# A change to a kernel

A Trainium2 kernel in raw Bass. Each change is traced through the code before it is run; then its result is given, and at the end why.

## The inputs

From the reference program:

~~~python
kernel_name = 'mk_xattn_ffn_d1_seqx_r4_51124d'
_drawn_inputs = setup_inputs
def setup_inputs(seed: int=0):
    np.random.seed(seed)
    _w = jnp.asarray
    def _rec_inputs():
        import jax
        import jax.numpy as jnp
        _rk = jax.random.key(seed)
        x = 7.22e-05 + 1 * jax.random.normal(jax.random.fold_in(_rk, 1), (2, 1024, 256), jnp.float32)
        _lenS = 1024 - jax.random.randint(jax.random.fold_in(_rk, 7), (2,), 0, max(1, 1024 // 4) + 1, jnp.int32)
        _lenS2 = 77 - jax.random.randint(jax.random.fold_in(_rk, 8), (2,), 0, max(1, 77 // 4) + 1, jnp.int32)
        _ctx_1024P = jax.random.normal(jax.random.fold_in(_rk, 11), (2, 16, 256), jnp.float32)
        _ctx_1024c = jax.random.dirichlet(jax.random.fold_in(_rk, 511), 0.3 * jnp.ones((16,), jnp.float32), (2, 77))
        _ctx_1024t = jnp.einsum('bsk,bkd->bsd', _ctx_1024c, _ctx_1024P)
        _ctx_1024t = _ctx_1024t * jax.lax.rsqrt(jnp.mean(jnp.square(_ctx_1024t)) + 1e-12) * 0.953939
        ctx_1024 = 4.13588e-05 + 0.999923 * (_ctx_1024t + 0.3 * jax.random.normal(jax.random.fold_in(_rk, 611), (2, 77, 256), jnp.float32))
        return (x, ctx_1024)
    x, ctx_1024 = _rec_inputs()
    def _L0_xattn_setup():
        import jax, jax.numpy as jnp
        import numpy as np
        N_HEAD = 16
        key = jax.random.key(seed)
        ks = jax.random.split(key, 5)
        b, l, d = (4, 512, 256)
        dh = d // N_HEAD
        return {'q': jax.random.normal(ks[0], (b, l, d), dtype=jnp.float32), 'kv': jax.random.normal(ks[1], (b, l, d), dtype=jnp.float32), 'Wq': jax.random.normal(ks[2], (d, d), dtype=jnp.float32) * 0.02, 'Wkv': jax.random.normal(ks[3], (2 * dh, d), dtype=jnp.float32) * 0.02, 'Wc': jax.random.normal(ks[4], (d, d), dtype=jnp.float32) * 0.02}
    _L0_xattn_all = _L0_xattn_setup()
    _L0_xattn_in = {k: v for k, v in _L0_xattn_all.items() if k in ('Wq', 'Wkv', 'Wc')}
    del _L0_xattn_all
    def _L0_ffn_setup():
        import jax, jax.numpy as jnp
        import numpy as np
        HIDDEN = 256
        INTER = 512
        NUM_EXPERTS = 8
        TOPK = 2
        STD = 0.02
        key = jax.random.key(seed)
        k1, k2, k3, k4 = jax.random.split(key, 4)
        return {'hidden_states': jax.random.normal(k1, (1, 512, HIDDEN), dtype=jnp.float32), 'w1': jax.random.normal(k2, (NUM_EXPERTS, 2 * INTER, HIDDEN), dtype=jnp.float32) * STD, 'w2': jax.random.normal(k3, (NUM_EXPERTS, HIDDEN, INTER), dtype=jnp.float32) * STD, 'router_w': jax.random.normal(k4, (NUM_EXPERTS, HIDDEN), dtype=jnp.float32) * STD}
    _L0_ffn_all = _L0_ffn_setup()
    _L0_ffn_in = {k: v for k, v in _L0_ffn_all.items() if k in ('w1', 'w2', 'router_w')}
    del _L0_ffn_all
    return {'x': x, 'ctx_1024': ctx_1024, 'L0_xattn_Wq': _L0_xattn_in['Wq'], 'L0_xattn_Wkv': _L0_xattn_in['Wkv'], 'L0_xattn_Wc': _L0_xattn_in['Wc'], 'L0_ffn_w1': _L0_ffn_in['w1'], 'L0_ffn_w2': _L0_ffn_in['w2'], 'L0_ffn_router_w': _L0_ffn_in['router_w']}
def setup_inputs(seed=0):
    import zlib
    import numpy as np
    out = dict(_drawn_inputs(seed))
    spreads = {}
    factors = {'L0_xattn_Wq': 8.0, 'L0_ffn_w1': 8.0, 'L0_ffn_w2': 8.0, 'L0_ffn_router_w': 8.0}
    for name, (base, spread) in spreads.items():
        noise = np.random.default_rng([zlib.crc32(name.encode()), seed]).standard_normal(out[name].shape)
        drawn = base * np.exp(spread * noise) if base else spread * noise
        out[name] = jnp.asarray(drawn.astype(out[name].dtype))
    for name, factor in factors.items():
        out[name] = (out[name] * factor).astype(out[name].dtype)
    return out
~~~

## The kernel

This version passes the check below. Parts that the changes do not touch are left out, as marked.

~~~python
import math
from contextlib import ExitStack
import concourse.bass as bass
from concourse import mybir
F32 = mybir.dt.float32
F32R = mybir.dt.float32r
F16 = mybir.dt.float16
BF16 = mybir.dt.bfloat16
I32 = mybir.dt.int32
U32 = mybir.dt.uint32
ALU = mybir.AluOpType
ACT = mybir.ActivationFunctionType
AX = mybir.AxisListType
ds = bass.ds
P = 128
D = 256
DC = D // P
B = 2
S = 1024
T = B * S // P
HT = 4
QW = HT * P
NH = T // HT
# ... lines 24 to 29 stand in the diff
SX = NK + 8
RW = D + 8
E = 8
FI = 512
FC = FI // P
BLK = 2 * S * B // P + E - 1
GR = 4
EARLY = 2 * 2 * QW // P - E + 1
LATE = BLK - EARLY
# ... lines 39 to 43 left out
EC = WC1 + WC2
NC = E * EC
# ... lines 46 to 49 left out
assert DH ** -0.5 == SCALE and NC % LR == 0 and T * E == P
STEPS = 4
SLOTS = 2 * STEPS
# ... lines 53 to 75 stand in the diff
    lows = nc.dram_tensor("lows", [NC, P, CW], BF16).ap()
    with ExitStack() as ctx:
        def sb(name, shape, dt=F32):
            return ctx.enter_context(nc.sbuf_tensor(name, shape, dt))
        def sem(name):
            return ctx.enter_context(nc.semaphore(name))
        ps = ctx.enter_context(nc.psum_tensor("ps", [P, 8, 512], F32))
# ... lines 83 to 96 left out
        ident = sb("ident", [P, P])
        tri = sb("tri", [P, P], BF16)
        ones = sb("ones", [P, P], BF16)
        sel = sb("sel", [P, H], F32R)
        slot4 = sb("slot4", [P, HT])
        X = sb("X", [P, T, D])
# ... lines 103 to 110 left out
        vc = sb("vc", [NK, B, 32])
# ... lines 112 to 129 left out
        pT = sb("pT", [P, 8, QW])
        uT = sb("uT", [P, 2, QW])
        rden = sb("rden", [P, HT, 4])
        oT = sb("oT", [P, HT, DC, P])
# ... lines 134 to 142 left out
        ef = sb("ef", [P, 2, HT])
        o12 = sb("o12", [P, 2, HT, E])
        pr = sb("pr", [P, 2, HT, E])
        cnt = sb("cnt", [P, HT, E], BF16)
        csum = sb("csum", [P, E])
        runs = sb("runs", [P, NH + 1, E], BF16)
        lm = sb("lm", [P, HT, E])
# ... lines 150 to 160 stand in the diff
        end = sb("end", [P, E])
        full = sb("full", [P, E])
        used = sb("used", [P, E])
        du = sb("du", [P, E])
        pickb = sb("pickb", [P, BLK], F16)
        eb = sb("eb", [P, BLK], I32)
        idx = sb("idx", [P, BLK], U32)
# ... lines 168 to 193 left out
        ebf, first, colb, tokp, idf = (scratch(LATE) for _ in range(5))
        ce = scratch(E * T).rearrange("p (e t) -> p e t", t=T)
# ... lines 196 to 224 left out
        consts = sem("consts")
# ... lines 226 to 259 left out
        ex_ok = sem("ex_ok")
        pv_mm = sem("pv_mm")
        ut_ok = sem("ut_ok")
        tu_mm = sem("tu_mm")
        rd_ok = sem("rd_ok")
        on_ok = sem("on_ok")
        o_tr = sem("o_tr")
        oT_ok = sem("oT_ok")
        wc_mm = sem("wc_mm")
        x2_ok = sem("x2_ok")
        g2_ok = sem("g2_ok")
# ... lines 271 to 288 left out
        sl_ok = sem("sl_ok")
# ... lines 290 to 292 left out
        tot_mm = sem("tot_mm")
# ... lines 294 to 296 left out
        idx_mm = sem("idx_mm")
        idx_ok = sem("idx_ok")
# ... lines 299 to 312 left out
        ob_ok = sem("ob_ok")
# ... lines 314 to 316 left out
        def _(sp):
# ... lines 318 to 351 left out
            def outer_lows(g):
                sp.wait_ge(pv_mm, NH * STEPS - 1 + g)
# ... lines 354 to 357 left out
            at = [0]
            def keep_until(stop):
                keep_lows(at[0], stop)
                at[0] = stop
# ... lines 362 to 371 left out
            keep_until(high_before(2, 7))
            keep_residual(1)
# ... lines 374 to 383 stand in the diff
            outer_lows(1)
            keep_residual(2)
# ... lines 386 to 389 left out
        def _(pool):
# ... lines 391 to 412 left out
            def splits(start, stop):
                for n in range(start, stop):
                    pool.wait_ge(hi_ok, n + 1)
                    if n >= LR:
                        pool.wait_ge(low_out[n % LR], 16 * (n // LR))
                    for h in range(2):
                        part = slice(2 * h * P, 2 * (h + 1) * P)
                        op = pool.tensor_tensor(low[:, n % LR, part], raw[:, n + 2, part], W[:, n, part].bitcast(F32),
                                                ALU.subtract)
                    op.then_inc(low_ok, 1)
            def deviations(v):
                pool.wait_ge(v2_ok, v + 1)
                pool.tensor_tensor(rs2[:], rs2[:], half[:], ALU.pow).then_inc(rs2_ok, 1)
                pool.tensor_scalar(nm2[:], mv2[:, :, 0], -1.0, None, ALU.mult).then_inc(ng2_ok, 1)
                pool.wait_ge(rs2_ok, v + 1)
                pool.wait_ge(ng2_ok, v + 1)
                pool.tensor_tensor(nm2[:], nm2[:], rs2[:], ALU.mult).then_inc(nm2_ok, 1)
            splits(0, high_before(1, 6))
# ... lines 431 to 437 stand in the diff
                pool.indirect_dma_start(out=xg[:, b % GR, :], out_offset=None,
                                        in_=rows[0:2 * QW, :] if b < EARLY else rows, in_offset=at_rows(b)
                                        ).then_inc(g_in[b % GR], 16)
            pool.wait_ge(idx_ok, 1)
            pool.wait_ge(xn2_ok, 2 * HT)
            pool.wait_ge(x2_out, 16 * 2)
            pool.wait_ge(rows_out, 16 * (2 + 2))
# ... lines 445 to 472 stand in the diff
            act.dma_start(CT, ctxT.rearrange("(c p) n -> p c n", p=P)).then_inc(gt_in, 16)
            act.dma_start(WQ, Wq.rearrange("(c p) n -> p c n", p=P)).then_inc(gt_in, 16)
# ... lines 475 to 491 left out
            act.copy(vv[:], ps[0:NK, 1, 160:160 + B * DH].rearrange("p (b n) -> p b n", b=B)).then_inc(kv_out, 1)
            highs = [0]
            def high(count):
                for _ in range(count):
                    n = highs[0]
                    if n >= NC:
                        return
                    highs[0] += 1
                    if n >= 2:
                        act.wait_ge(low_ok, n - 1)
                    if n % EC == 0:
                        act.wait_ge(raw_in[n // EC], 16)
                    act.copy(W[:, n, :], raw[:, n + 2, :]).then_inc(hi_ok, 1)
# ... lines 505 to 508 left out
            def q_high(u, j):
                act.wait_ge(q_mm, 2 * u + j + 1)
                act.copy(qh[:, u, j, :], ps[:, 4 + j, :]).then_inc(qh_ok, 1)
            def maxima_turned(u):
                act.wait_ge(mx_tr, u + 1)
                act.copy(mT[:], ps[:, 5, :]).then_inc(mT_ok, 1)
            def exps(u, s):
# ... lines 516 to 519 left out
                act.activation(pT[0:NK, 4 * (n % 2):4 * (n % 2) + 4, :], ps[0:NK, 0:4, :], ACT.Exp).then_inc(ex_ok, 1)
            def sums_out(u, s):
                n = u * STEPS + s
# ... lines 523 to 529 stand in the diff
            def weights(v):
                act.wait_ge(lm_ok, v + 1)
# ... lines 532 to 540 left out
            act.copy(WC[:, :, D:RW], ps[:, 2, 16:16 + DC * E].rearrange("p (c e) -> p c e", c=DC)).then_inc(wr_out, 1)
# ... lines 542 to 556 left out
            def x2_normal(v, tiles):
                act.wait_ge(nm2_ok, v + 1)
                act.wait_ge(rows_out, 32 + 16 * v)
                for i in tiles:
                    act.activation(xn2[:, i, :], X[:, v * HT + i, :], ACT.Identity, bias=nm2[:, i:i + 1],
                                   scale=rs2[:, i:i + 1]).then_inc(xn2_ok, 1)
            for u in range(NH - 1):
                for k in range(SLOTS):
# ... lines 565 to 572 left out
                    if u == 2 and k == 1:
                        weights(0)
# ... lines 575 to 593 stand in the diff
            sums_out(3, 3)
            heads_turned(3, 0)
            heads_turned(3, 1)
            def rows_in(b):
                act.wait_ge(gx_tr, b + 1)
                act.copy(x_hi, ps[:, 2, 0:D]).then_inc(xh_ok, 1)
                act.wait_ge(xh_ok, b + 1)
                act.copy(x_b, x_hi.bitcast(F32)).then_inc(xb_ok, 1)
            def result(b, j, first):
# ... lines 603 to 606 left out
                act.activation(ob[:, j, :], ps[:, 4, 0:D], ACT.Copy, scale=xg[:, j, ds(e + D, 1)]).then_inc(ob_ok, 1)
            def step(i, first, last):
                for j in range(GR if not last else BLK - i * GR):
                    b = i * GR + j
                    act.wait_ge(h_mm, b + 1)
                    act.activation(sg, ps[:, 0, :], ACT.Silu).then_inc(sg_ok, 1)
                    if not (last and b == BLK - 1):
                        rows_in(b + 1)
                    if not (first and j == 0):
                        result(b - 1, (j - 1) % GR, first)
                    act.wait_ge(y_tr, b + 1)
# ... lines 618 to 628 stand in the diff
                if i == EARLY // GR:
                    act.wait_ge(eb_ok, 2)
# ... lines 631 to 636 left out
        def _(dve):
            dve.wait_ge(iotas, 5)
            dve.tensor_scalar(ident[:], iota_f[:], iota_p[:, 0:1], None, ALU.is_equal).then_inc(consts, 1)
            dve.memset(ones_f, 1.0).then_inc(consts, 1)
            dve.memset(ones[:], 1.0).then_inc(consts, 1)
            dve.tensor_scalar(tri[:], iota_f[:], iota_p[:, 0:1], None, ALU.is_gt).then_inc(consts, 1)
            dve.tensor_scalar(row_i[:], iota_i[:], 31, None, ALU.bitwise_and).then_inc(consts, 1)
            dve.tensor_scalar(iota_i[:], iota_i[:], 4, 3, ALU.logical_shift_right, ALU.bitwise_and).then_inc(consts, 1)
            dve.wait_ge(consts, 6)
            dve.tensor_tensor(sel[:], row_i[:], iota_f[:, 0:H], ALU.is_equal).then_inc(consts, 1)
            dve.tensor_tensor(slot4[:], iota_i[:, 0:HT], iota_f[:, 0:HT], ALU.is_equal).then_inc(consts, 1)
            def moments(u):
                here = slice(u * HT, (u + 1) * HT)
                dve.wait_ge(x_in[u], 16)
                for t in range(u * HT, (u + 1) * HT):
                    dve.bn_stats(st[:, t, :], X[:, t, :]).then_inc(ln_st, 1)
# ... lines 653 to 703 left out
            def spread(b):
                counted, k1, kx, kp = mask_rows(b)
                dve.tensor_tensor(kb[:, b, 0], kp.unsqueeze(1).broadcast_to([P, HT, NK]),
                                  slot4[:].unsqueeze(2).broadcast_to([P, HT, NK]), ALU.mult).then_inc(kb_ok, 1)
                dve.tensor_scalar(vc[:, b, 0:DH], vv[:, b, :], cc[:, b:b + 1], None, ALU.mult).then_inc(kb_ok, 1)
                dve.tensor_copy(vc[:, b, DH:DH + 1], cc[:, b:b + 1]).then_inc(kb_ok, 1)
# ... lines 710 to 713 left out
            def maxima(u, k):
                t, j = divmod(k, 2)
                at = logit_bank(u * SLOTS + k)
                dve.wait_ge(l1_mm, u * SLOTS + k + 1)
                if u >= 2 and k == 0:
                    dve.wait_ge(mx_tr, u - 1)
                dve.tensor_reduce(mx[:, t, u % 2, j * 8:j * 8 + 8].rearrange("p (r h) -> p r h", r=2),
                                  ps[:, at:at + 2, 0:HT * NK].rearrange("p r (h n) -> p r h n", n=NK),
                                  AX.X, ALU.max, negate=True).then_inc(mx_ok, 1)
            def normalise(u, s):
                n = u * STEPS + s
                j, o = divmod(s, 2)
# ... lines 726 to 732 stand in the diff
                                  uv[:, :, :, 0:DH], rden[:].unsqueeze(3).broadcast_to([P, HT, 4, DH]), ALU.mult
                                  ).then_inc(on_ok, 1)
            def residual(v, i):
# ... lines 736 to 739 left out
                dve.tensor_tensor(X[:, q, :], X[:, q, :], ps[:, WC_AT[v][i], 0:D], ALU.add).then_inc(x2_ok, 1)
                dve.tensor_tensor(g2[:, i, :], ps[:, WC_AT[v][i], D:RW], x0[:, q, :], ALU.add).then_inc(g2_ok, 1)
                dve.wait_ge(x2_ok, q + 1)
                dve.bn_stats(st2[:, i, :], X[:, q, :]).then_inc(st2_ok, 1)
                dve.wait_ge(g2_ok, q + 1)
# ... lines 745 to 750 left out
            def choose(v):
# ... lines 752 to 754 left out
                dve.tensor_scalar(rs2[:], mv2[:, :, 1], EPS, None, ALU.add).then_inc(v2_ok, 1)
                dve.wait_ge(top, TOPS * v + 2 * HT)
                dve.tensor_copy(ef[:], j8[:, :, 0:2].rearrange("p t k -> p k t")).then_inc(top, 1)
# ... lines 758 to 765 left out
                dve.tensor_tensor(cnt[:], o12[:, 0], o12[:, 1], ALU.add).then_inc(cnt_s, 1)
                dve.wait_ge(cnt_s, v + 1)
                dve.tensor_reduce(csum[:], cnt[:].rearrange("p t e -> p e t"), AX.X, ALU.add).then_inc(run_ok, 1)
                dve.wait_ge(run_ok, 2 * v + 1)
                dve.tensor_tensor(runs[:, v + 1, :], runs[:, v, :], csum[:], ALU.add).then_inc(run_ok, 1)
            def scaled(v):
                wide = lambda a: a.unsqueeze(2).broadcast_to([P, HT, E])
                dve.wait_ge(rs2_ok, v + 1)
                dve.tensor_tensor(lm[:], g2[:], v8[:, :, 0:1].broadcast_to([P, HT, E]), ALU.subtract).then_inc(weigh, 1)
                dve.wait_ge(weigh, 4 * v + 1)
                dve.tensor_tensor(lm[:], lm[:], wide(rs2[:]), ALU.mult).then_inc(lm_ok, 1)
            def weighed(v):
                wide = lambda a: a.unsqueeze(2).broadcast_to([P, HT, E])
                dve.wait_ge(exr_ok, v + 1)
                dve.tensor_reduce(sme[:], ex[:], AX.X, ALU.add).then_inc(weigh, 1)
                dve.wait_ge(weigh, 4 * v + 2)
                dve.reciprocal(sme[:], sme[:]).then_inc(weigh, 1)
                dve.tensor_tensor(ex[:], ex[:], cnt[:], ALU.mult).then_inc(weigh, 1)
                dve.wait_ge(weigh, 4 * v + 4)
                dve.wait_ge(rows_out, 32 + 16 * v)
                dve.tensor_tensor(xr[:, :, D:RW], ex[:], wide(sme[:]), ALU.mult).then_inc(rows_ok, 1)
            LINKS = 6
# ... lines 788 to 810 stand in the diff
                columns(v)
            def hots(v, start, stop):
                for n in range(start, stop):
                    i = n % HT
                    dve.tensor_scalar(bval[:, n, :], iota_h[:, :, 0:HC], colf[:, n:n + 1], tok_f[:, v * HT + i:v * HT + i + 1],
                                      ALU.is_equal, ALU.mult).then_inc(hot_ok, 1)
                    dve.tensor_scalar(asel[:, n, :], iota_h[:, :, 0:HC], rmf[:, n:n + 1], None, ALU.is_equal).then_inc(hot_ok, 1)
            def table(v):
                dve.wait_ge(tab_mm, v + 1)
                if v == 0:
                    dve.tensor_copy(tab[:], ps[:, TABLE_AT[v], 320:320 + P]).then_inc(tab_ok, 1)
                else:
                    dve.wait_ge(tab_ok, v)
                    dve.tensor_tensor(tab[:], ps[:, TABLE_AT[v], 320:320 + P], tab[:], ALU.add).then_inc(tab_ok, 1)
            moments(0)
            dve.wait_ge(kv_in, 16)
            dve.tensor_copy(WKR.rearrange("p c (s w) -> p c s w", w=DH),
                            WKV[:, :, 0:DH].unsqueeze(2).broadcast_to([P, DC, P // DH, DH])).then_inc(kv_rep, 1)
# ... lines 829 to 831 left out
            dve.scalar_tensor_tensor(RT[:], ps[:, 2, 0:E].unsqueeze(1).broadcast_to([P, DC, E]), -1.0 / D, RT[:],
                                     ALU.mult, ALU.add).then_inc(rt_ok, 1)
            dve.wait_ge(rt_ok, 1)
            for b in range(B):
                dve.tensor_copy(GT[:, :, b, NK:SX], RT[:]).then_inc(gx_ok, 1)
            moments(2)
# ... lines 838 to 849 stand in the diff
            picks(0)
# ... lines 851 to 870 left out
            def link(ins):
                planned[0] += 1
                ins.then_inc(plan, 1)
                dve.wait_ge(plan, planned[0])
            def wide_e(a, n):
                return a.unsqueeze(1).broadcast_to([P, n, E])
            def find_blocks(ends, n):
                link(dve.tensor_tensor(ebc[:, 0:n], blk_f[:, 0:n].unsqueeze(2).broadcast_to([P, n, E]), wide_e(ends[:], n),
                                       ALU.is_ge))
                link(dve.tensor_reduce(ebf[:, 0:n], ebc[:, 0:n], AX.X, ALU.add))
            def early_blocks():
# ... lines 882 to 888 stand in the diff
                link(dve.tensor_reduce(end[:], cum[:], AX.X, ALU.add))
                find_blocks(end, EARLY)
                dve.tensor_scalar(eb[:, 0:EARLY], ebf[:, 0:EARLY], float(E - 1), None, ALU.min).then_inc(eb_ok, 1)
            def early_columns():
                link(dve.tensor_tensor(ebn[:, 0:EARLY], ebc[:, 0:EARLY], wide_e(full[:], EARLY), ALU.mult))
                link(dve.tensor_reduce(first[:, 0:EARLY], ebn[:, 0:EARLY], AX.X, ALU.add))
                link(dve.tensor_tensor(first[:, 0:EARLY], blk_f[:, 0:EARLY], first[:, 0:EARLY], ALU.subtract))
                link(dve.scalar_tensor_tensor(colb[:, 0:EARLY], ebf[:, 0:EARLY], float(T), first[:, 0:EARLY],
                                              ALU.mult, ALU.add))
# ... lines 898 to 904 stand in the diff
                link(dve.tensor_tensor(used[:], used[:], full[:], ALU.min))
# ... lines 906 to 912 stand in the diff
            def late_ends():
                link(dve.tensor_tensor(cum[:], lt8[:], wide_e(nb[:], E), ALU.mult))
                link(dve.tensor_reduce(end[:], cum[:], AX.X, ALU.add))
                link(dve.tensor_tensor(nb[:], du[:], nb[:], ALU.subtract))
# ... lines 917 to 922 stand in the diff
                link(dve.scalar_tensor_tensor(first, first, used[:, 0:1], blk_f[:, 0:LATE], ALU.add, ALU.add))
                link(dve.scalar_tensor_tensor(colb, ebf, float(T), first, ALU.mult, ALU.add))
                dve.tensor_scalar(pickb[:, EARLY:BLK], colb, iota_p[:, 0:1], None, ALU.is_equal).then_inc(pickb_ok, 1)
            def rows_late():
                dve.wait_ge(idx_mm, 2)
                link(dve.tensor_copy(tokp, ps[:, 7, 456:456 + LATE]))
                link(dve.tensor_scalar(idf, tokp, 0.0, spare[:, 0:1], ALU.is_equal, ALU.mult))
                dve.scalar_tensor_tensor(idx[:, EARLY:BLK], tokp, -1.0, idf, ALU.add, ALU.add).then_inc(idx_ok, 1)
            for u in range(NH - 1):
                v = u - 1
                for k in range(SLOTS):
# ... lines 934 to 963 left out
                    if u == 2 and k == 2:
                        hots(0, 3, 6)
# ... lines 966 to 988 stand in the diff
            def gated(b):
# ... lines 990 to 994 left out
            def step(i, blocks, last):
                for j in range(blocks):
                    b = i * GR + j
                    gated(b)
                    if not (last and j == blocks - 1):
                        rows_low(b + 1)
# ... lines 1001 to 1047 stand in the diff
                between(b)
                y_lows(b)
# ... lines 1050 to 1054 left out
        def _(pe):
# ... lines 1056 to 1122 left out
            def logits(u, k):
# ... lines 1124 to 1127 left out
                at, last = logit_bank(u * SLOTS + k), logit_last(u * SLOTS + k)
# ... lines 1129 to 1153 left out
            def scores_turned(u, s):
# ... lines 1155 to 1158 left out
                if n == 0:
                    pe.wait_ge(xT_ok, 2 * NH)
                    pe.wait_ge(sc_used, NH)
                else:
                    pe.wait_ge(ex_ok, n)
# ... lines 1164 to 1173 left out
            def fill(bank, count, width=4):
                for _ in range(count):
                    pe.matmul(ps[:, bank, 0:width * P].rearrange("p (n q) -> p n q", q=P), ones[:],
# ... lines 1177 to 1198 stand in the diff
                if g == 0 and v + 1 < NH:
                    pe.wait_ge(mT_ok, v + 2)
                if g == 0 and v == 1:
                    pe.wait_ge(sl_ok, 2)
                if g and HEADS_AT[v][0] == HEADS_AT[v][1]:
                    pe.wait_ge(oT_ok, 2 * v + 1)
# ... lines 1205 to 1209 left out
            def combine(v, i):
                pe.wait_ge(oT_ok, 2 * v + 2)
# ... lines 1212 to 1221 stand in the diff
            def ranks(v):
                pe.wait_ge(cnt_s, v + 1)
# ... lines 1224 to 1227 left out
                if v == 1:
                    pe.wait_ge(mx_ok, SLOTS * NH)
                if v >= 2:
                    pe.wait_ge(sl_ok, 2 * v)
# ... lines 1232 to 1240 left out
            def place(v):
                pe.wait_ge(hot_ok, 4 * HT * (v + 1))
                if v == 0:
                    pe.wait_ge(x2_ok, 2 * HT)
                    pe.wait_ge(g2_ok, 2 * HT)
                if v == 1:
                    pe.wait_ge(mx_ok, SLOTS * NH)
                if v >= 2:
                    pe.wait_ge(x2_ok, T)
                    pe.wait_ge(g2_ok, T)
                for n in range(2 * HT):
                    mm = pe.matmul(ps[:, TABLE_AT[v], 320:320 + P], bval[:, n, 0:P], asel[:, n, 0:P], start=(n == 0),
                                   stop=(n == 2 * HT - 1))
                mm.then_inc(tab_mm, 1)
# ... lines 1255 to 1288 left out
            logits(1, 0)
            turn_maxima(0)
# ... lines 1291 to 1304 stand in the diff
                    if k == 7:
                        turn_maxima(u + 1)
# ... lines 1307 to 1326 left out
                    if u >= 1 and k == 4:
                        combine(v, 1)
                    if u >= 1 and k == 5:
# ... lines 1330 to 1369 stand in the diff
                    mm = pe.transpose(ps[:, 2, c * P:(c + 1) * P], xg[:, j, c * P:(c + 1) * P], ident[:])
# ... lines 1371 to 1381 stand in the diff
                                           start=(k == 0 and c == 0), stop=(k == 2 and c == DC - 1))
                mm.then_inc(h_mm, 1)
# ... lines 1384 to 1393 left out
            def turn_y(b):
                pe.wait_ge(y_ok, b + 1)
                for c in range(FC):
                    mm = pe.transpose(ps[:, 3, c * P:(c + 1) * P], yb[:, c * P:(c + 1) * P], ident[:])
# ... lines 1398 to 1404 stand in the diff
                    b = i * GR + j
                    final = last and j == blocks - 1
# ... lines 1407 to 1412 left out
                    e_next = expert(b + 1) if j and not final else None
                    if aside:
                        amid(b)
                    if not (first and j == 0):
                        if not (first and j == 1):
                            pe.wait_ge(ob_ok, b - 1)
                        outer(b - 1, e_last)
                    if j == 0:
# ... lines 1421 to 1459 stand in the diff
            pe.wait_ge(ob_ok, BLK - 1)
            outer(BLK - 1, e)
# ... lines 1462 to 1488 left out
~~~

## The check

Each version is built for the chip and then run in the instruction-level simulator with its race detector on. The run must end, and the outputs must be finite and agree with the reference within bounds. A version can fail by a data race, a semaphore race, a deadlock, NaN or inf, wrong values, a read of memory that it has not written, or a refusal by the build. The simulator fills memory that was never written with NaN and refuses most reads of bytes that still belong to an earlier tile.

## Change 1, to the kernel above

~~~diff
--- before.py
+++ after.py
@@ -24,6 +24,7 @@
 HR = 3
 HC = -(-P // HR)
 HW = HR * HC
+ODD = 3
 NK = 77
 H = 16
 DH = D // H
@@ -53,23 +54,28 @@
 COUNTS = (6, 5)
 RANK_AT = (5, 6, 6, 6)
 TABLE_AT = (5, 7, 7, 5)
+TOTAL_AT = (7, 6)
 HEADS_AT = ((5, 5), (5, 5), (5, 7), (1, 3))
-WC_AT = ((5, 5, 5, 5), (5, 5, 5, 5), (5, 7, 5, 7), (5, 7, 5, 7))
+WC_AT = ((5, 5, 5, 5), (5, 5, 5, 5), (5, 5, 5, 5), (7, 5, 7, 5))
 LEAD = 2
 KB = 8
 CHAIN = 7
-HIGH_HEAD = (0, 0, 2, 0, 3)
-HIGH_SLOT = (2, 2, 2, 2, 2, 1, 1, 1)
+HIGH_HEAD = (0, 0, 2, 3, 4)
+HIGH_SLOT = ((2, 2, 2, 1, 2, 1, 1, 1), (2, 2, 2, 2, 2, 1, 1, 1), (2, 2, 2, 2, 2, 1, 1, 1))
 HIGH_FIRST = sum(HIGH_HEAD)
 def ahead(u, k):
     w, n = divmod(SLOTS * (u + 1) + k + LEAD, SLOTS)
     return (w, n) if w < NH else None
 def logit_bank(n):
     return 0 if n < SLOTS and n % 2 else 6
+def sums_bank(n):
+    return 6 if n >= SLOTS // 2 * (NH - 1) and n % 2 else 4
+def combined_last(n):
+    return max((m + 1 for m in range(n) if WC_AT[m // HT][m % HT] == WC_AT[n // HT][n % HT]), default=0)
 def logit_last(n):
     return max((m for m in range(n) if logit_bank(m) == logit_bank(n)), default=None)
 def high_before(u, k):
-    n = HIGH_FIRST + u * sum(HIGH_SLOT) + sum(HIGH_SLOT[:k])
+    n = HIGH_FIRST + sum(sum(slots) for slots in HIGH_SLOT[:u]) + sum(HIGH_SLOT[u][:k] if k else ())
     return min(NC, n)
 def build(nc, x, ctxT, Wq, WqT, WkvT, Wc, WcT, routerT, w, out):
     rows = nc.dram_tensor("rows", [(T + 1) * P, RW], F32).ap()
@@ -150,11 +156,11 @@
         ex = sb("ex", [P, HT, E])
         base = sb("base", [P, HT, E])
         sme = sb("sme", [P, HT])
-        slot = sb("slot", [P, 2 * HT])
-        sloti = sb("sloti", [P, 2 * HT], I32)
-        bki = sb("bki", [P, 2 * HT], I32)
-        rmi = sb("rmi", [P, 2 * HT], I32)
-        rmf = sb("rmf", [P, 2 * HT])
+        slot = sb("slot", [P, ODD * ODD])
+        sloti = sb("sloti", [P, ODD * ODD], I32)
+        bki = sb("bki", [P, ODD * ODD], I32)
+        rmi = sb("rmi", [P, ODD * ODD], I32)
+        rmf = sb("rmf", [P, ODD * ODD])
         colf = sb("colf", [P, 2 * HT])
         tab = sb("tab", [P, P], F16)
         nb = sb("nb", [P, E])
@@ -374,10 +380,8 @@
             keep_until(high_before(3, 0))
             inner_lows(4)
             inner_lows(5)
-            keep_until(high_before(3, 0) + 1)
             keep_rows(1)
             inner_lows(6)
-            keep_until(high_before(3, 0) + 2)
             inner_lows(7)
             keep_until(NC)
             outer_lows(0)
@@ -431,7 +435,7 @@
             deviations(0)
             splits(high_before(1, 6), high_before(2, 6))
             deviations(1)
-            splits(high_before(2, 6), NC)
+            splits(high_before(2, 6), high_before(3, 0))
             def at_rows(b):
                 return bass.IndirectOffsetOnAxis(ap=idx[:, b:b + 1], axis=0)
             def gather(b):
@@ -445,28 +449,33 @@
             def weights_pow(v):
                 pool.wait_ge(lm_ok, v + 1)
                 pool.tensor_tensor(ex[:], base[:], lm[:], ALU.pow).then_inc(exr_ok, 1)
-            for b in range(GR):
-                gather(b)
-            deviations(2)
-            weights_pow(2)
-            for b in range(GR, BLK + GR):
-                c = b - GR
-                pool.wait_ge(ob_ok, c + 1)
+            def scatter(c):
                 if c >= 1:
                     pool.wait_ge(sc_out, 16 * c)
                 if c == EARLY:
                     pool.wait_ge(x2_out, 16 * NH)
                 pool.indirect_dma_start(out=out[0:2 * QW, :] if c < EARLY else out, out_offset=at_rows(c),
                                         in_=ob[:, c % GR, :], in_offset=None, compute_op=ALU.add).then_inc(sc_out, 16)
+            for b in range(GR):
+                gather(b)
+            splits(high_before(3, 0), NC)
+            deviations(2)
+            weights_pow(2)
+            for b in range(GR, BLK + GR):
+                c = b - GR
+                pool.wait_ge(ob_ok, c + 1)
                 if b == EARLY:
+                    scatter(c)
                     pool.wait_ge(idx_ok, 2)
                     pool.wait_ge(rows_out, 16 * (NH + 2))
                 if b < BLK:
                     gather(b)
-                if b == GR:
+                if b == GR + 3:
+                    weights_pow(3)
+                if b != EARLY:
+                    scatter(c)
+                if b == GR + 1:
                     deviations(NH - 1)
-                if b == GR + 1:
-                    weights_pow(3)
             pool.wait_ge(sc_out, 16 * BLK)
         @block.scalar
         def _(act):
@@ -523,7 +532,7 @@
                 act.wait_ge(pv_mm, n + 1)
                 if n >= 2:
                     act.wait_ge(tu_mm, n - 1)
-                act.copy(uT[:, n % 2, :], ps[:, 4, :]).then_inc(ut_ok, 1)
+                act.copy(uT[:, n % 2, :], ps[:, sums_bank(n), :]).then_inc(ut_ok, 1)
             def heads_turned(v, g):
                 act.wait_ge(o_tr, 2 * v + g + 1)
                 act.copy(oT[:, 2 * g:2 * g + 2].rearrange("p t c q -> p (t c q)"), ps[:, HEADS_AT[v][g], :]).then_inc(oT_ok, 1)
@@ -575,19 +584,17 @@
                         x2_normal(0, (0, 1))
                     if u == 2 and k == 3:
                         x2_normal(0, (2, 3))
-                    high(HIGH_SLOT[k])
+                    high(HIGH_SLOT[u][k])
             weights(1)
             exps(3, 0)
+            x2_normal(1, (0, 1))
             heads_turned(2, 0)
             heads_turned(2, 1)
             exps(3, 1)
             sums_out(3, 0)
-            x2_normal(1, (0, 1))
-            high(1)
+            x2_normal(1, (2, 3))
             exps(3, 2)
             sums_out(3, 1)
-            x2_normal(1, (2, 3))
-            high(1)
             exps(3, 3)
             sums_out(3, 2)
             high(NC)
@@ -618,11 +625,14 @@
                     act.copy(y_hi, ps[:, 3, :]).then_inc(yh_ok, 1)
                     act.wait_ge(yh_ok, b + 1)
                     act.copy(y_b, y_hi.bitcast(F32)).then_inc(yb_ok, 1)
+                    if first and j == 0:
+                        x2_normal(2, (0, 1))
+                    if first and j == 1:
+                        x2_normal(2, (2, 3))
                     if first and j == 3:
                         x2_normal(3, (0, 1))
             act.wait_ge(eb_ok, 1)
             rows_in(0)
-            x2_normal(2, range(HT))
             step(0, True, False)
             x2_normal(3, (2, 3))
             for i in range(1, OPEN):
@@ -726,7 +736,7 @@
                 dve.wait_ge(tu_mm, n + 1)
                 if u and s == 0:
                     dve.wait_ge(o_tr, 2 * u)
-                uv = ps[:, 4, :].rearrange("p (t h w) -> p t h w", h=4, w=32)
+                uv = ps[:, sums_bank(n), :].rearrange("p (t h w) -> p t h w", h=4, w=32)
                 dve.reciprocal(rden[:], uv[:, :, :, DH]).then_inc(rd_ok, 1)
                 dve.wait_ge(rd_ok, n + 1)
                 dve.tensor_tensor(on[:].rearrange("p t (j r o w) -> p t j r o w", j=2, r=4, o=2)[:, :, j, :, o, :],
@@ -788,23 +798,25 @@
             def ranked(v, n, ins):
                 ins.then_inc(rt_l, 1)
                 dve.wait_ge(rt_l, LINKS * v + n)
+            def odd(t):
+                return t[:].rearrange("p (a b) -> p a b", b=ODD)
             def slots(v):
                 dve.wait_ge(pre_mm, v + 1)
-                if v % 2:
-                    dve.wait_ge(tot_mm, v // 2 + 1)
+                if v == 3:
+                    dve.wait_ge(tot_mm, 2)
                 rank = ps[:, RANK_AT[v], 320:320 + HT * E].rearrange("p (t e) -> p t e", e=E)
                 for k in range(2):
                     dve.tensor_tensor(pr[:, k], o12[:, k], rank, ALU.mult).then_inc(sl_ok, 1)
                 dve.wait_ge(sl_ok, 2 * v + 2)
-                ranked(v, 1, dve.tensor_reduce(slot[:], pr[:].rearrange("p k t e -> p (k t) e"), AX.X, ALU.add))
-                ranked(v, 2, dve.tensor_copy(sloti[:], slot[:]))
+                ranked(v, 1, dve.tensor_reduce(slot[:, 0:2 * HT], pr[:].rearrange("p k t e -> p (k t) e"), AX.X, ALU.add))
+                ranked(v, 2, dve.tensor_copy(sloti[:], odd(slot)))
             def columns(v):
-                ranked(v, 3, dve.tensor_scalar(rmi[:], sloti[:], P - 1, None, ALU.bitwise_and))
-                ranked(v, 4, dve.tensor_scalar(bki[:], sloti[:], 7, None, ALU.logical_shift_right))
+                ranked(v, 3, dve.tensor_scalar(rmi[:], odd(sloti), P - 1, None, ALU.bitwise_and))
+                ranked(v, 4, dve.tensor_scalar(bki[:], odd(sloti), 7, None, ALU.logical_shift_right))
                 if v:
                     dve.wait_ge(tab_mm, v)
-                ranked(v, 5, dve.tensor_copy(rmf[:], rmi[:]))
-                ranked(v, 6, dve.scalar_tensor_tensor(colf[:], ef[:].rearrange("p k t -> p (k t)"), float(T), bki[:],
+                ranked(v, 5, dve.tensor_copy(rmf[:], odd(rmi)))
+                ranked(v, 6, dve.scalar_tensor_tensor(colf[:], ef[:].rearrange("p k t -> p (k t)"), float(T), bki[:, 0:2 * HT],
                                                       ALU.mult, ALU.add))
             def places(v):
                 slots(v)
@@ -838,12 +850,13 @@
             moments(3)
             dve.memset(vc[:], 0.0).then_inc(consts, 1)
             dve.memset(du[:], 0.0).then_inc(consts, 1)
+            dve.memset(slot[:], 0.0).then_inc(consts, 1)
             dve.memset(base[:], math.e).then_inc(consts, 1)
             dve.memset(runs[:], 0.0).then_inc(consts, 1)
             dve.wait_ge(iotas, 12)
             dve.tensor_scalar(lt8[:], cum[:], 0.0, None, ALU.is_ge).then_inc(consts, 1)
             dve.memset(xr[:], 0.0).then_inc(pad_ok, 1)
-            dve.wait_ge(consts, 13)
+            dve.wait_ge(consts, 14)
             def q_lows(u):
                 q_low(u, 0)
                 q_low(u, 1)
@@ -882,7 +895,7 @@
                 dve.wait_ge(tot_mm, 1)
                 dve.wait_ge(x2_out, 16)
                 dve.wait_ge(xn2_ok, HT)
-                link(dve.scalar_tensor_tensor(ce, ps[:, 6, 456:456 + E].unsqueeze(2).broadcast_to([P, E, T]), 1.0 - P,
+                link(dve.scalar_tensor_tensor(ce, ps[:, TOTAL_AT[0], 456:456 + E].unsqueeze(2).broadcast_to([P, E, T]), 1.0 - P,
                                               k128[:].unsqueeze(1).broadcast_to([P, E, T]), ALU.add, ALU.is_gt))
                 link(dve.tensor_reduce(full[:], ce, AX.X, ALU.add))
                 link(dve.tensor_tensor(cum[:], lt8[:], wide_e(full[:], E), ALU.mult))
@@ -898,7 +911,7 @@
                 dve.tensor_scalar(pickb[:, 0:EARLY], colb[:, 0:EARLY], iota_p[:, 0:1], None, ALU.is_equal).then_inc(pickb_ok, 1)
             def rows_early():
                 dve.wait_ge(idx_mm, 1)
-                dve.tensor_scalar(idx[:, 0:EARLY], ps[:, 6, 456:456 + EARLY], -1.0, None, ALU.add).then_inc(idx_ok, 1)
+                dve.tensor_scalar(idx[:, 0:EARLY], ps[:, 7, 456:456 + EARLY], -1.0, None, ALU.add).then_inc(idx_ok, 1)
             def plan_used():
                 link(dve.tensor_tensor(used[:], full[:], end[:], ALU.subtract))
                 link(dve.tensor_scalar(used[:], used[:], float(EARLY), 0.0, ALU.add, ALU.max))
@@ -906,7 +919,7 @@
                 link(dve.tensor_tensor(du[:, 0:E - 1], used[:, 1:E], used[:, 0:E - 1], ALU.subtract))
             def late_counts():
                 dve.wait_ge(tot_mm, 2)
-                link(dve.tensor_tensor(ce, ps[:, 6, 456:456 + E].unsqueeze(2).broadcast_to([P, E, T]),
+                link(dve.tensor_tensor(ce, ps[:, TOTAL_AT[1], 456:456 + E].unsqueeze(2).broadcast_to([P, E, T]),
                                        k128[:].unsqueeze(1).broadcast_to([P, E, T]), ALU.is_gt))
                 link(dve.tensor_reduce(nb[:], ce, AX.X, ALU.add))
                 link(dve.tensor_tensor(nb[:], nb[:], used[:], ALU.subtract))
@@ -917,6 +930,7 @@
             def late_blocks():
                 find_blocks(end, LATE)
                 dve.tensor_scalar(eb[:, EARLY:BLK], ebf, float(E - 1), None, ALU.min).then_inc(eb_ok, 1)
+            def late_firsts():
                 link(dve.tensor_tensor(ebn, ebc, wide_e(nb[:], LATE), ALU.mult))
                 link(dve.tensor_reduce(first, ebn, AX.X, ALU.add))
             def late_columns():
@@ -966,23 +980,23 @@
                     if u == 2 and k == 3:
                         hots(0, 6, 8)
                         weighed(0)
-            places(1)
+            slots(1)
             normalise(2, 3)
+            columns(1)
             hots(1, 0, 8)
             weighed(1)
             residual(2, 0)
             normalise(3, 0)
             table(1)
             early_blocks()
+            early_columns()
             normalise(3, 1)
-            early_columns()
+            rows_early()
+            plan_used()
+            normalise(3, 2)
             residual(2, 1)
-            rows_early()
-            normalise(3, 2)
+            normalise(3, 3)
             residual(2, 2)
-            normalise(3, 3)
-            residual(2, 3)
-            choose(2)
             def rows_low(b):
                 dve.wait_ge(xh_ok, b + 1)
                 dve.tensor_tensor(x_lo, ps[:, 2, 0:D], x_hi.bitcast(F32), ALU.subtract).then_inc(xl_ok, 1)
@@ -1001,47 +1015,50 @@
                     y_lows(b)
             def between(b):
                 if b == 0:
+                    scaled(2)
+                    slots(2)
+                if b == 1:
+                    hots(2, 2, 4)
+                if b == 2:
+                    weighed(2)
+                if b == 3:
+                    hots(2, 4, 6)
+                if b == 4:
+                    columns(3)
+                if b == 5:
+                    hots(3, 6, 8)
+                if b == 6:
+                    late_blocks()
+            def behind(b):
+                if b == 0:
+                    residual(3, 0)
+                    columns(2)
+                    hots(2, 0, 2)
+                if b == 1:
                     residual(3, 1)
-                if b == 1:
-                    weighed(2)
+                    residual(3, 2)
                 if b == 2:
-                    hots(2, 3, 5)
+                    residual(3, 3)
+                    choose(3)
                 if b == 3:
-                    columns(3)
+                    hots(2, 6, 8)
+                    scaled(3)
+                    slots(3)
                 if b == 4:
-                    hots(3, 5, 7)
+                    hots(3, 0, 6)
                 if b == 5:
                     weighed(3)
-                if b == 6:
-                    late_columns()
-                if b == 7:
-                    rows_late()
-            def behind(b):
-                if b == 0:
-                    residual(3, 2)
-                    hots(2, 0, 3)
-                if b == 1:
-                    residual(3, 3)
-                    choose(3)
-                if b == 2:
-                    hots(2, 5, 8)
-                    scaled(3)
-                    slots(3)
-                if b == 3:
-                    hots(3, 0, 5)
-                if b == 4:
-                    hots(3, 7, 8)
                     table(2)
-                    plan_used()
                     late_counts()
-                if b == 5:
                     late_ends()
                     table(3)
-                    late_blocks()
+                if b == 6:
+                    late_firsts()
+                    late_columns()
+                    rows_late()
             rows_low(0)
-            scaled(2)
-            residual(3, 0)
-            places(2)
+            residual(2, 3)
+            choose(2)
             for b in range(OPEN * GR):
                 gated(b)
                 rows_low(b + 1)
@@ -1177,22 +1194,25 @@
                               tri[:].unsqueeze(1).broadcast_to([P, width, P]), start=True, stop=True)
             def sums(u, s):
                 n = u * STEPS + s
-                if n:
-                    pe.wait_ge(on_ok, n)
+                last = max((m for m in range(n) if sums_bank(m) == sums_bank(n)), default=None)
+                if last is not None:
+                    pe.wait_ge(on_ok, last + 1)
+                elif n:
+                    pe.wait_ge(sl_ok, 4)
                 else:
                     pe.wait_ge(ql_ok, 2 * NH)
                 if u == 0:
                     fill(4, 2)
                 pe.wait_ge(ex_ok, n + 1)
                 for r in range(4):
-                    mm = pe.matmul(ps[r * 32:(r + 1) * 32, 4, :], vc[:, u // 2, :], pT[0:NK, 4 * (n % 2) + r, :],
+                    mm = pe.matmul(ps[r * 32:(r + 1) * 32, sums_bank(n), :], vc[:, u // 2, :], pT[0:NK, 4 * (n % 2) + r, :],
                                    start=True, stop=True)
                 mm.then_inc(pv_mm, 1)
             def turn_sums(u, s):
                 n = u * STEPS + s
                 pe.wait_ge(ut_ok, n + 1)
                 for i in range(HT):
-                    mm = pe.transpose(ps[:, 4, i * P:(i + 1) * P], uT[:, n % 2, i * P:(i + 1) * P], ident[:])
+                    mm = pe.transpose(ps[:, sums_bank(n), i * P:(i + 1) * P], uT[:, n % 2, i * P:(i + 1) * P], ident[:])
                 mm.then_inc(tu_mm, 1)
             def turn_heads(v, g):
                 pe.wait_ge(on_ok, (v + 1) * STEPS)
@@ -1212,10 +1232,12 @@
                 if v == 0 and i == 0:
                     pe.wait_ge(wc_in, 32)
                     pe.wait_ge(wr_out, 1)
-                before = v * HT + i - (WC_AT[v][0] != WC_AT[v][1])
-                if before > 0 and (v, i) != (2, 1):
-                    pe.wait_ge(x2_ok, max(before, 2 * HT) if v == 2 else before)
-                    pe.wait_ge(g2_ok, max(before, 2 * HT) if v == 2 else before)
+                before = combined_last(v * HT + i)
+                if before:
+                    pe.wait_ge(x2_ok, before)
+                    pe.wait_ge(g2_ok, before)
+                if (v, i) == (3, 0):
+                    pe.wait_ge(idx_ok, 1)
                 for c in range(DC):
                     mm = pe.matmul(ps[:, WC_AT[v][i], 0:RW], oT[:, i, c, :], WC[:, c, :], start=(c == 0), stop=(c == DC - 1))
                 mm.then_inc(wc_mm, 1)
@@ -1291,14 +1313,12 @@
             logits(1, 1)
             def totals(g):
                 pe.wait_ge(run_ok, 2 * (2 * g + 2))
-                pe.matmul(ps[:, 6, 456:456 + E], ones[:], runs[:, 2 * g + 2, :], start=True, stop=True).then_inc(tot_mm, 1)
+                pe.matmul(ps[:, TOTAL_AT[g], 456:456 + E], ones[:], runs[:, 2 * g + 2, :], start=True, stop=True).then_inc(tot_mm, 1)
             def tokens(g):
                 pe.wait_ge(tab_ok, 2 * g + 2)
                 pe.wait_ge(pickb_ok, g + 1)
-                if g:
-                    pe.wait_ge(g2_ok, T)
                 at, n = (EARLY, LATE) if g else (0, EARLY)
-                pe.matmul(ps[:, 7 if g else 6, 456:456 + n], tab[:], pickb[:, at:at + n], start=True, stop=True).then_inc(idx_mm, 1)
+                pe.matmul(ps[:, 7, 456:456 + n], tab[:], pickb[:, at:at + n], start=True, stop=True).then_inc(idx_mm, 1)
             for u in range(NH - 1):
                 for k in range(SLOTS):
                     v = u - 1
@@ -1330,40 +1350,36 @@
                         combine(v, 3)
                     if u >= 1 and k == 7:
                         ranks(v)
-                    if u == 2 and k == 7:
-                        totals(0)
             scores_turned(3, 0)
             turn_sums(2, 3)
             fill(7, 2)
             turn_heads(2, 0)
             turn_heads(2, 1)
-            fill(4, 2)
             scores_turned(3, 1)
             sums(3, 0)
             combine(2, 0)
-            combine(2, 1)
             scores_turned(3, 2)
             turn_sums(3, 0)
+            totals(0)
             place(1)
             sums(3, 1)
             scores_turned(3, 3)
-            combine(2, 2)
             turn_sums(3, 1)
             sums(3, 2)
-            fill(6, 2)
+            combine(2, 1)
             tokens(0)
+            sums(3, 3)
+            fill(0, 2)
             turn_sums(3, 2)
-            combine(2, 3)
-            pe.wait_ge(ex_ok, NH * STEPS)
-            fill(0, 3)
-            sums(3, 3)
-            fill(0, 3)
+            fill(0, 2)
             turn_sums(3, 3)
-            fill(0, 3)
+            combine(2, 2)
+            fill(0, 2)
             turn_heads(3, 0)
             turn_heads(3, 1)
             fill(0, 3)
-            combine(3, 0)
+            combine(2, 3)
+            fill(0, 3)
             def turn_rows(j, value):
                 pe.wait_ge(g_in[j], value)
                 for c in range(DC):
@@ -1371,11 +1387,13 @@
                 mm.then_inc(gx_tr, 1)
             def chunk(t, n):
                 return t[:, ds(n, 1), :].rearrange("p a w -> p (a w)")
-            def inner(b, e):
+            def inner(b, e, amidst=None):
                 pe.wait_ge(xh_ok, b + 1)
                 pe.wait_ge(xl_ok, b + 1)
                 pe.wait_ge(xb_ok, b + 1)
                 for k, (part, wts) in enumerate(((x_hi, W), (x_lo, W), (x_b, W1lo))):
+                    if amidst and k == 2:
+                        amidst()
                     for c in range(DC):
                         for f in range(2):
                             mm = pe.matmul(ps[:, f, :], part[:, c * P:(c + 1) * P], chunk(wts, e * WC1 + (2 * c + f)),
@@ -1398,7 +1416,7 @@
                 mm.then_inc(y_tr, 1)
             def expert(b):
                 return pe.value_load(eb[0:1, ds(b, 1)], min_val=0, max_val=E - 1)
-            def step(i, first, last, aside=None):
+            def step(i, first, last, aside=False):
                 e_last = e = None
                 blocks = BLK - i * GR if last else GR
                 for j in range(blocks):
@@ -1421,39 +1439,39 @@
                         e = expert(b)
                         e_next = None if final else expert(b + 1)
                     turn_y(b)
-                    if aside:
-                        aside(b)
                     if not final:
-                        inner(b + 1, e_next)
+                        inner(b + 1, e_next, third if aside and b + 1 == 6 else None)
                     e_last, e = e, e_next
                 return e_last
-            def aside(b):
+            def third():
+                place(3)
+            def amid(b):
                 if b == 0:
+                    combine(3, 0)
+                    ranks(2)
+                if b == 1:
+                    combine(3, 1)
                     combine(3, 2)
-                if b == 1:
+                if b == 2:
                     combine(3, 3)
-            def amid(b):
-                if b == 2:
+                if b == 3:
                     ranks(3)
                     totals(1)
-                if b == 3:
+                if b == 4:
                     place(2)
-                if b == 5:
-                    place(3)
                 if b == 7:
                     tokens(1)
             turn_rows(0, 16)
-            ranks(2)
-            combine(3, 1)
+            pe.wait_ge(oT_ok, 2 * NH)
             pe.wait_ge(hi_ok, NC)
             pe.wait_ge(low1_in, 16 * E)
             pe.wait_ge(eb_ok, 1)
             inner(0, expert(0))
-            step(0, True, False, aside)
+            step(0, True, False, True)
             for i in range(1, OPEN):
                 if i == EARLY // GR:
                     pe.wait_ge(eb_ok, 2)
-                step(i, False, False, aside)
+                step(i, False, False, True)
             with pe.Fori(OPEN, LAST) as i:
                 step(i, False, False)
             e = step(LAST, False, True)
~~~

### Trace

1. The hunks, in order.
- Constants: `ODD`, `TOTAL_AT = (7, 6)`, `WC_AT`, `HIGH_HEAD`, per-`u` `HIGH_SLOT`, `sums_bank`, `combined_last`, `high_before`.
- `slot`, `sloti`, `bki`, `rmi`, `rmf` grow to 9 columns.
- SP: two `keep_until` calls go.
- Pool: `splits` is cut at `high_before(3, 0)`. `scatter` now follows `gather`, except at `b == EARLY`. `deviations(3)` and `weights_pow(3)` move.
- ACT: `sums_out` reads `sums_bank(n)`; `x2_normal(1)` and `x2_normal(2)` move.
- DVE: `odd` views, `memset(slot)`, `consts` 14, the first total read from bank 7, `rows_early` from bank 7. The tail, `between` and `behind` are re-dealt.
- PE: `sums`, `turn_sums`, `combine`, `totals` and `tokens` change banks and waits; the tail, `amid` and `third` change.

2. High counts. `HIGH_FIRST` = 9 and the slot rows sum to 12, 13, 13, so `high_before(3,0)` = 47. D=256 and FI=512 fit EC=6, NC=48 (`chunk` indices give WC1=4). `inner_lows(7)` would need chunks 28 to 31, and 47 are kept, so the removed `keep_until` calls leave nothing short. `HIGH_SLOT[3]` would be out of range, but `if k else ()` avoids it.

3. Can ACT and Pool lock over `low_ok`? `high_before(1,6)` = 9+12+11 = 32. At u=1, k=7, n=33 waits for `low_ok` 32, which is done before `deviations(0)`. `high_before(2,6)` = 45; at u=2, k=7, n=46 waits for 45, also done. The last one, n=47 in `high(NC)`, waits for 46, which follows `deviations(1)` but no gather. Pool's split of 47 then waits for `hi_ok` 48 after the gathers, and ACT needs no gather to get there. No cycle. How SP drains the ring during the larger head is left out.

4. The 9-column tiles. `tensor_reduce` writes `slot[:, 0:2 * HT]`; column 8 comes from `memset(slot[:], 0.0)`, covered by `wait_ge(consts, 14)`: 8 + vc, du, slot, base, runs, lt8 = 14. `bki[:, 0:2 * HT]` matches the 8 of `ef` and `colf`; `hots` reads `rmf` at n<8. The output is `[P, 9]` and the input `[P, 3, 3]`, equal in elements but not in shape. The Trainium skill's VectorE performance page lets the two-port mode engage when the outermost dims are both even or odd and equal; 9 against 3 is neither, so the mismatch looks meant to keep the shared port free. Whether the builder insists on equal shapes is not printed: a remaining risk, not a finding.

5. Bank 6 as a second sums bank. `sums_bank` gives 6 for n=13 and 15. For n=13 `last` is None, so `sl_ok` 4 is awaited: both multiplies of `slots(1)` have finished reading `ranks(1)`. n=14 has last=12 and waits `on_ok` 13; n=15 has last=13 and waits 14. DVE reaches `slots(1)` before `normalise(2, 3)`, and `sums(3, 0)` needs `on_ok` 12, so no loop forms. `ranks(2)` reuses bank 6 after `turn_heads(3, 0)` waited for `on_ok` 16. `ranks(3)` waits `sl_ok` 6, after `slots(2)`.

6. Bank 7. Heads (2,1) go there and ACT reads them; `combine(2, 0)` waits `oT_ok` 6 before `totals(0)` is issued. `place(1)` starts its own complete group in columns 320 to 447. DVE reads total 0 only after `table(1)`, which waits `tab_mm` 2, so no PE write to bank 7 is in flight: the next one, `tokens(0)`, waits `pickb_ok` 1, which follows `early_blocks`. Columns 456 on are overwritten only then. `combine(3, 0)` has `combined_last(12)` = 0 but waits `idx_ok` 1, after `rows_early` read the bank. That closes the collision.

7. `combine` by `combined_last`. (2,0) waits 8, (2,1) 9, (2,2) 10, (2,3) 11, (3,1) 12, (3,2) 13, (3,3) 14. DVE supplies `residual(2,1)` after `normalise(3,2)` and `residual(2,2)` after `normalise(3,3)`. PE issues (2,2) after `turn_sums(3,3)`, so both sides advance. (3,3) in `amid(2)` needs `residual(3,1)`, in `behind(1)`.

8. Removed waits. `pe.wait_ge(ex_ok, NH * STEPS)` before `fill(0, ...)`: `sums(3, 3)` now precedes it and waits `ex_ok` n+1 = 16. `g2_ok` T in `tokens(1)`: `place(2)` already waited `x2_ok` and `g2_ok` T on the same queue. `inner(0)` writes bank 1, which held heads; the new `wait_ge(oT_ok, 2 * NH)` covers that. `tot_mm` for `slots(1)`: total 0 no longer shares its bank.

9. DVE tail, middle trip. `rows_early` waits `idx_mm` 1; `tokens(0)` follows `combine(2, 1)`, which needs `residual(2, 0)`, earlier on DVE. `normalise(3, 1)` waits `turn_sums(3, 1)`, which PE issues before that. No cycle.

10. Do overwritten tiles keep their readers? g2: `scaled(2)` is in `between(0)` and `residual(3, 0)` in `behind(0)`. cnt: `weighed(2)` in `between(2)`, `choose(3)` in `behind(2)`. ef: `columns(2)` in `behind(0)`. rmf and colf: `hots(2, 6, 8)` in `behind(3)`, `columns(3)` in `between(4)`, which waits `tab_mm` 3 and so guards bval from `hots(3, ...)`. `weigh`: `scaled(3)` follows `weighed(2)`.

11. Later block trips. `place(2)` in `amid(4)` needs `hot_ok` 48, reached in `behind(3)`. `place(3)` sits in `inner(6)` during b=5 and needs 64: `hots(3, 6, 8)` in `between(5)` supplies it before `y_lows(5)`. `table(3)` in `behind(5)` then proceeds. `late_blocks` is in `between(6)`. `rows_late` in `behind(6)` waits `idx_mm` 2 from `amid(7)`; PE gets past `inner(7)` because `rows_low(7)` ran in trip 6. Lines 1407 to 1412 are hidden, but no printed wait crosses this.

12. Pool loop. b=4: `ob_ok` 1, gather 4, scatter 0. b=5: gather 5, scatter 1, then `deviations(3)` waits `choose(3)` in `behind(2)`; that needs blocks up to 3, gathered already. b=7: gather 7, `weights_pow(3)` waits `scaled(3)` in `behind(3)`, then scatter 3. `weighed(3)` in `behind(5)` needs that. b=9=EARLY: scatter 5, then `idx_ok` 2 and `rows_out` 96, gather 9, no second scatter. For b≥39 only scatters remain, each c once. `gather(b)` reuses slot b%4 only after `ob_ok` b-3, when the old block's weight column has been read.

13. ACT. `x2_normal(2, ...)` at j=0 and 1 waits `nm2_ok` 3; `deviations(2)` precedes the Pool loop. `x2_normal(3, (0, 1))` at j=3 needs `choose(3)`, whose DVE trip needs only ACT's trip 2. `x2_normal(1, ...)` ahead of `heads_turned(2, 0)` needs `deviations(1)`, not the tail.

14. Weighing: no race, lost wait or cycle stands in the printed lines. The riskiest new access is PE writing bank 6 in `sums(3, 1)` beside DVE's rank read, closed by `pe.wait_ge(sl_ok, 4)`. What is left is a refusal of the `[P, 9]` against `[P, 3, 3]` operands, and hidden ring waits. The forecast is a pass.

Verdict before the run: it passes the check (chance of passing: 75 in 100).

### Result

The version failed with a data race.

~~~text
RaceCondition: Single-core race (core 0)
WRITE(oT) without proper synchronization with prior op READ(oT) which is PE instruction #870, but this WRITE is only synchronized with PE instructions through #866.
Prior Instruction I-3883 :  PE Matmult wait:S[g2_ok]>=11 out=[dt.float32@ps_set+2560:[[4096, 128], [1, 264]]] in=[dt.float32@WC_set:[[528, 128], [1, 264]], dt.float32@oT_set+768:[[1024, 128], [1, 128]]] start_tensor_calc=True stop_tensor_calc=False tile_size=(128, 128) tile_position=(0, 0) 
Current Instruction I-1141 : ACT TensorCopy wait:S[o_tr]>=8 out=[dt.float32@oT_set+512:[[1024, 128], [1, 512]]] in=[dt.float32@ps_set+1536:[[4096, 128], [1, 512]]]  update:S[oT_ok]++1
~~~

## Trying a fix

The WRITE is ACT's heads_turned(3, 1): it waits o_tr >= 8 and copies bank 3 (ps+1536) into oT[:, 2:4], elements 512 to 1023. The READ is PE #870, the c = 0 matmul of combine(2, 3): g2_ok >= 11, oT+768, bank 5. PE now issues turn_heads(3, 1), fill(0, 3), then combine(2, 3). The eighth o_tr increment comes with #866, the three fills are #867 to #869, so ACT may overwrite tile 3 before #870 reads it. The change set this off by moving combine(2, 3) behind turn_heads; before, it preceded sums(3, 3). A repair must put that read before the o_tr increment. Moving it beside combine(2, 2) does so without a semaphore. The other combines of v = 2 already precede turn_heads(3, 0), and those of v = 3 have no later oT writer.

~~~diff
--- before.py
+++ after.py
@@ -1376,8 +1376,8 @@
             combine(2, 2)
             fill(0, 2)
+            combine(2, 3)
             turn_heads(3, 0)
             turn_heads(3, 1)
             fill(0, 3)
-            combine(2, 3)
             fill(0, 3)
             def turn_rows(j, value):
~~~

PE completes matmuls in program order, so o_tr 7 and 8 now cover both reads of combine(2, 3). Its wait for 11 residuals needs residual(2, 2), which follows normalise(3, 3) on DVE and needs only turn_sums(3, 3) and combine(2, 2), both issued earlier, so no cycle forms. No count, bank or space changes. The remaining risk is a second fault hidden behind this race, in the re-dealt block trips or left-out waits; a pass is more likely than not. Chance of passing: 77 in 100.

The patched version passed the check.

The run confirms that the earlier place of `combine(2, 3)` closes the race and that no second fault shows; the patched version was not run on a chip. The waits in `residual`, lines 736 to 739, are left out, so that `residual(2, 2)` needs "only" what the try names cannot be read from the printed code; that the run ended shows there is no deadlock. "A repair must put that read before the o_tr increment" is false: a wait on `wc_mm` for 12 in ACT ahead of `heads_turned(3, 1)` would also order it. The cure gives up the overlap of both head transposes with the wait for `residual(2, 2)`, though `turn_heads(3, 0)` refills only tiles 0 and 1.

## Why change 1 failed

The Trainium skill's TensorE page says that matmuls start and complete in program order, so a semaphore raised by a transpose covers the reads issued before it and none issued later. The original kernel had the combine ahead of both transposes.

A chip would be exposed too. Engines are ordered only by semaphores, and PE can still be waiting for its residuals while ACT overwrites group 2's heads with group 3's. Whether wrong numbers come out there was not tested.

The trace in hindsight. Step 10 asked "Do overwritten tiles keep their readers?" and went through g2, cnt, ef, rmf and colf, but not oT, although the diff reorders oT's reader. Step 7 checked only when `combine(2, 3)` may start ("(2,3) 11"), not what may overwrite its input. Step 8 looked at the wait for `oT_ok` 8 ahead of `inner(0)`, a wait of PE on ACT's refill, which cannot hold that refill back until the combine has read. Step 14's "no race" rested on these.

The clue is in `oT[:, 2 * g:2 * g + 2]`: oT has no index for the group `v`, so each group's heads replace the last group's. The refill's one printed wait, `act.wait_ge(o_tr, 2 * v + g + 1)`, had to be set against the new order of the PE tail. The counts in steps 3 and 7 recount correctly.

To carry over. When a read is moved later on its engine past the instruction whose semaphore lets another engine refill the same tile or buffer slot, check that the refill's wait still covers the read of the old contents, not just the read's own waits.
